# A change to a kernel

A Trainium2 kernel in raw Bass. Each change is traced through the code before it is run; then its result is given, and at the end why.

## The inputs

From the reference program:

~~~python
kernel_name = 'mk_adaln_d1_jaxref_r4_6a21e9'
~~~

The reference program's inputs, by name, type and shape:

~~~text
L0_attn_x: float32 [8, 512, 256]
L0_attn_wq: float32 [256, 256]
L0_attn_bq: float32 [256]
L0_attn_wk: float32 [256, 256]
L0_attn_bk: float32 [256]
L0_attn_wv: float32 [256, 256]
L0_attn_bv: float32 [256]
L0_attn_wo: float32 [256, 256]
L0_attn_bo: float32 [256]
L0_ffn_shared_up: float32 [2, 128, 256]
L0_ffn_shared_down: float32 [2, 256, 128]
L0_ffn_routed_up: float32 [16, 128, 256]
L0_ffn_routed_down: float32 [16, 256, 128]
L0_ffn_router_w: float32 [16, 256]
L0_c: float32 [8, 256]
L0_wmod: float32 [256, 1536]
~~~

## The kernel

This version passes the check below. Parts that the changes do not touch are left out, as marked.

~~~python
import concourse.bass as bass
from concourse import mybir
from contextlib import ExitStack
F32 = mybir.dt.float32
F16 = mybir.dt.float16
U32 = mybir.dt.uint32
I32 = mybir.dt.int32
ALU = mybir.AluOpType
ACT = mybir.ActivationFunctionType
AX = mybir.AxisListType
B, S, D = 8, 512, 256
H, DH = 16, 16
E, NSH, NEX = 128, 2, 18
NR, TOPK = NEX - NSH, 4
P = 128
TT = S // P
DC = D // P
G, GH = 4, 4
U = GH * TT
VW = DH + 1
HALF = NEX // 2
EPS = 1e-5
SCALE = DH ** -0.5
MINGATE = 0.25
SETS = [0, 5, 10, 14, 18]
SETLEN = max(b - a for a, b in zip(SETS, SETS[1:]))
SET_OF = [sum(c >= e for e in SETS[1:]) for c in range(NEX)]
UP_SET = {2: 0, 3: 1, 0: 2, 1: 3}
DOWN_SET = {3: 0, 0: 1, 1: 2, 2: 3}
EXTRAS = {(0, 1): [("oT", 0)], (0, 2): [("oT", 1)], (0, 3): [("oT", 2)], (0, 4): [("oT", 3)],
          (0, 6): [("onT", 0)], (0, 7): [("onT", 1)], (0, 9): [("wo", 0)], (0, 11): [("wo", 1)],
          (0, 12): [("stats1", 0)], (0, 17): [("rows2", 0)],
          (1, 0): [("h2T", 0)], (1, 2): [("h2T", 1)], (1, 3): [("rows1", 0)], (1, 5): [("h1T", 0)],
          (1, 6): [("h1T", 1)], (1, 7): [("logit", 0)], (1, 8): [("top", 0)],
          (1, 10): [("qk", 0)], (1, 12): [("e16", 0)], (1, 13): [("qk", 1)], (1, 14): [("gates", 0)],
          (2, 2): [("gateT", 0)], (2, 4): [("qk", 2)], (2, 6): [("qk", 3)], (2, 17): [("final", 0)],
          (3, 3): [("v", 0)], (3, 6): [("v", 1)]}
NO_MAX = {0: (0, 1, 2, 3, 4), 1: (0, 5, 6, 10), 2: (0, 1, 4, 6), 3: (0, 3, 6, 9)}
def slot_order(s):
    out = []
    maxima = [("max", (s + 1) * U + u) if s < 3 else ("max0", u) for u in range(U)]
    downs = [("down", d) for d in range(TT * SETS[DOWN_SET[s]], TT * SETS[DOWN_SET[s] + 1])]
    ups = [("up", c) for c in range(*SETS[UP_SET[s]:UP_SET[s] + 2])]
    for u in range(U):
        out += EXTRAS.get((s, u), [])
        if u not in NO_MAX[s]:
            out.append(maxima.pop(0))
        out.append(("exp", s * U + u))
        left = U - 1 - u
        while u and downs and len(downs) * (U - 1) > left * TT * SETLEN:
            out.append(downs.pop(0))
    assert not downs
    for j, up in enumerate(ups):
        out += EXTRAS.get((s, U + j), [])
        if j == 3:
            out += maxima + [("maxT", s + 1) if s < 3 else ("maxT0", 0)]
            maxima = []
        out.append(up)
        if j < 3:
            out += maxima[:2]
            maxima = maxima[2:]
        else:
            out.append(("pv", s * TT + j - 3))
    out += [("pv", s * TT + kc) for kc in range(len(ups) - 3, TT)]
    return out
ORDER = [(s, item) for s in range(G) for item in slot_order(s)]
V_KINDS = ("max", "max0", "maxT", "maxT0", "oT", "onT", "wo", "v", "logit", "gateT")
R_KINDS = ("exp", "h1T", "qk", "h2T", "up")
NV, NRB = 2, 3
PER = {"max": 64, "maxT": 4, "exp": 64, "oT": 4, "onT": 2, "wo": 2, "v": 2, "logit": 1, "gateT": 1,
       "h1T": 2, "qk": 4, "h2T": 2, "up": NEX, "pv": 4, "down": NEX * TT}
def true_item(item):
    kind, n = item
    if kind in ("max0", "maxT0"):
        return kind[:-1], n, 1
    if kind in ("h1T", "qk", "v", "stats1", "rows1"):
        return kind, n, 1
    if kind == "up":
        return kind, n, -1 if SET_OF[n] < 2 else -2
    if kind == "down":
        return kind, n, -1 if SET_OF[n // TT] < 1 else -2
    if kind == "final":
        return kind, n, -2
    return kind, n, 0 if kind in ("max", "maxT", "exp", "pv") else -1
def ring(kinds, banks):
    seq = [item for _, item in ORDER if item[0] in kinds]
    assert len(seq) % banks == 0, len(seq)
    found = {}
    for j, item in enumerate(seq):
        users = [(seq[(j - banks * r) % len(seq)], (j - banks * r) // len(seq)) for r in range(1, 60)]
        found[item] = (j % banks, users)
    return found
RINGS = {**ring(V_KINDS, NV), **ring(R_KINDS, NRB)}
def exists(b):
    return not isinstance(b, int) or 0 <= b < B
def hi_steps(c):
    return 2 * c - min(c, NSH)
def is_at(i, n):
    return isinstance(i, int) and i == n
def wait(eng, sem, per, b, k):
    value = b * per + k
    if isinstance(value, int) and value <= 0:
        return
    eng.wait_ge(sem, value)
def block_kernel(nc, x, c_t, wmod, wqkvo, bqk_in, bv, bo, w_up, w_down, router, out):
    q_d = nc.dram_tensor("q_parts", (2, DC, P, S), F16, kind="Internal").ap()
    k_d = nc.dram_tensor("k_parts", (2, DC, P, S), F16, kind="Internal").ap()
    gmod_d = nc.dram_tensor("gate_mods", (B, 2 * D), F32, kind="Internal").ap()
    tmod_d = nc.dram_tensor("feature_mods", (B, P, 8), F32, kind="Internal").ap()
    gate_d = nc.dram_tensor("gates_by_expert", (NR, S), F32, kind="Internal").ap()
    ctx = ExitStack()
    with ctx:
        def sb(name, shape, dt=F32):
            return ctx.enter_context(nc.sbuf_tensor(name, shape, dt))
        def sem(name):
            return ctx.enter_context(nc.semaphore(name))
# ... lines 117 to 129 left out
        ga_all, gb_all = sb("ga_all", [P, 1, D]), sb("gb_all", [P, 1, D])
        x_pre = sb("x_pre", [P, TT, D])
        x_post2 = [sb(f"x_post{b}", [P, TT, D]) for b in range(2)]
        rows = sb("rows", [P, TT, D])
        f_ring = sb("f_ring", [P, 2, S])
        h1 = [sb(f"h1_{n}", [P, DC, S], F16) for n in ("hi", "lo")]
        qk = [sb(f"qk_{n}", [P, 2, S], F16) for n in ("hi", "lo")]
        z2 = [[sb(f"z{b}_{n}", [P, DC, S], F16) for n in ("hi", "lo")] for b in range(2)]
# ... lines 138 to 144 left out
        gelu = sb("gelu", [P, 4, S])
        gates = sb("gates", [P, 8, S])
        gate_rows = sb("gate_rows", [NR, S])
        stats = sb("stats", [P, TT, 6])
        mv = [sb(f"mean_var{n}", [P, TT, 2]) for n in range(2)]
# ... lines 150 to 170 left out
        VB = [ctx.enter_context(nc.psum_tensor(f"vector_bank{n}", [P, S], F32)) for n in range(NV)]
        RB = [ctx.enter_context(nc.psum_tensor(f"scalar_bank{n}", [P, S], F32)) for n in range(NRB)]
        OB = ctx.enter_context(nc.psum_tensor("pv_bank", [P, S], F32))
        DB = [ctx.enter_context(nc.psum_tensor(f"down_bank{n}", [P, S], F32)) for n in range(2)]
        made = {k: sem(f"made_{k}") for k in PER}
        taken = {k: sem(f"taken_{k}") for k in PER}
        s_const = sem("constants_ready")
        s_passed = sem("waits_passed")
        s_w4, s_mod_in, s_small = sem("w4_loaded"), sem("mod_loaded"), sem("biases_loaded")
        s_w4s, s_silu, s_setup_mm, s_setup_v = sem("w4_split"), sem("silu_steps"), sem("mods_made"), sem("setup_vector")
# ... lines 181 to 184 left out
        s_ga, s_gb = sem("ga_loaded"), sem("gb_loaded")
        s_ln1, s_ln2 = sem("ln1_steps"), sem("ln2_steps")
        s_rs1, s_rs2 = sem("rstd1_steps"), sem("rstd2_steps")
        s_h1lo, s_qklo, s_h2lo = sem("h1_lo"), sem("qk_lo"), sem("h2_lo")
        s_hi = sem("hi_parts_written")
        s_qkst, s_aug = [sem("qk0_stored"), sem("qk1_stored")], sem("score_operands_loaded")
        s_xg = sem("residual_plus_gated_bias")
        s_on = sem("normalised_steps")
        s_zsplit = sem("z_split_steps")
        s_res = sem("residual_steps")
        s_top, s_e16 = sem("router_steps"), sem("router_exp")
        s_gst, s_gld = sem("gates_stored"), sem("gates_loaded")
        s_ehi, s_elo = sem("expert_hi_made"), sem("expert_lo_made")
        s_fin, s_out = sem("final_steps"), sem("out_stored")
        s_aug0 = sem("score_operand_constants")
        def wait_apart(eng, sem, per, b, k):
            wait(eng, sem, per, b, k)
            if not isinstance(b, int):
                eng.sem_inc(s_passed, 1)
        block = ctx.enter_context(nc.Block())
        def bank(item):
            kind = item[0]
            n = RINGS[item][0]
            return (VB if kind in V_KINDS else RB)[n]
        def wait_bank(eng, item, i):
            for prev, back in RINGS[item][1]:
                kind, n, lag = true_item(prev)
                b = i + back + lag
                if exists(b) or (not isinstance(i, int)):
                    wait(eng, taken[kind], PER[kind], b, n + 1)
                    return
        def iterations(eng, body):
            for i in (-1, 0, 1, 2):
                body(i, i % 2)
            with eng.Fori(0, 2) as j:
                body(j * 2 + 3, 1)
                body(j * 2 + 4, 0)
            for i in (7, 8, 9):
                body(i, i % 2)
        def items(i, s):
            for item in slot_order(s):
                kind, n, lag = true_item(item)
                if exists(i + lag):
                    yield item, kind, n, i + lag
        @block.sync
        def _(sp):
# ... lines 231 to 242 left out
            def body(i, par):
                b = i + 1
                if exists(b):
                    wait_apart(sp, s_ln1, 12, b, 0)
                    sp.dma_start(x_pre[:], x[b].rearrange("(t p) d -> p t d", t=TT)).then_inc(s_xpre, 16)
                    wait_apart(sp, taken["h1T"], 2, b, 0)
                    sp.dma_start(mod_pre[:], tmod_d[b]).then_inc(s_mpre, 16)
                b = i - 1
                if exists(b):
                    wait_apart(sp, s_out, 16, b - 1, 0)
                    sp.dma_start(x_post2[1 - par][:], x[b].rearrange("(t p) d -> p t d", t=TT)).then_inc(s_xpost, 16)
                    wait_apart(sp, taken["h2T"], 2, b, 0)
                    sp.dma_start(mod_post[:], tmod_d[b]).then_inc(s_mpost, 16)
                    wait_apart(sp, s_res, 2, b, 0)
                    sp.dma_start(ga_all[:, 0, :], gmod_d[b, 0:D].partition_broadcast(P)).then_inc(s_ga, 16)
                if exists(i - 2):
                    wait_apart(sp, s_fin, 4, i - 2, 0)
                    sp.dma_start(gb_all[:, 0, :], gmod_d[i - 2, D:2 * D].partition_broadcast(P)).then_inc(s_gb, 16)
                b = i + 1
                if exists(b):
                    qa, ka = q_aug[1 - par], k_aug[1 - par]
                    for n in range(4):
                        dst = (q_d, k_d)[n // 2]
                        wait_apart(sp, s_qklo, 4, b, n + 1)
                        if n == 0:
                            wait_apart(sp, s_aug, 16 * 14, b, 0)
                        for part in range(2):
                            sp.dma_start(dst[part, n % 2], qk[part][:, n % 2, :]).then_inc(s_qkst[n % 2], 16)
                        if n % 2 == 1:
                            for m in range(2):
                                wait_apart(sp, s_qkst[m], 64, b, 32 * (n // 2 + 1))
                            if n == 1:
                                wait_apart(sp, made["exp"], 64, i, 0)
                                wait_apart(sp, made["max"], 64, i, 0)
                            aug = (qa, ka)[n // 2]
                            for par2 in range(2):
                                for row, part in ((0, 0), (16, n // 2 == 0), (48, n // 2)):
                                    src = dst[int(part)].rearrange("c (p two d) t -> two d (c p) t", two=2, d=DH)[par2]
                                    at = 64 * par2 + row
                                    sp.dma_start(aug[at:at + DH, :, :], src).then_inc(s_aug, 16)
                    for par2 in range(2):
                        sp.dma_start(qa[64 * par2 + 32:64 * par2 + 33, :, :].rearrange("r a (b n) -> r (a b) n", b=2),
                                     zero_row[0:1, :].unsqueeze(1).broadcast_to([1, H, S // 2])).then_inc(s_aug, 16)
                b = i - 1
                if is_at(i, 0):
# ... lines 288 to 292 left out
                        sp.dma_start(dst, src).then_inc(s_wst, 16)
                if exists(b):
                    wait_apart(sp, taken["gateT"], 1, b, 1)
                    wait_apart(sp, s_gld, 32, b, 0)
                    sp.dma_start(gate_d, gate_rows[:, :]).then_inc(s_gst, 16)
                    wait_apart(sp, s_gst, 16, b, 16)
                    wait_apart(sp, s_ehi, hi_steps(NEX), b, 0)
                    sp.dma_start(gates[:, :, :], gate_d[0:8, :].partition_broadcast(P)).then_inc(s_gld, 16)
                if exists(i - 2):
                    wait_apart(sp, s_fin, 4, i - 2, 4)
                    sp.dma_start(out[i - 2].rearrange("(t p) d -> p t d", t=TT), x_post2[par][:]).then_inc(s_out, 16)
                if exists(b):
                    wait_apart(sp, s_ehi, hi_steps(NEX), b, hi_steps(NSH + 8))
                    sp.dma_start(gates[:, :, :], gate_d[8:NR, :].partition_broadcast(P)).then_inc(s_gld, 16)
            iterations(sp, body)
            sp.wait_ge(s_out, 16 * B)
            sp.wait_ge(s_gst, 16 * B)
            for m in range(2):
                sp.wait_ge(s_qkst[m], 64 * B)
        @block.gpsimd
        def _(pool):
            pool.memset(ident[:], 0.0).then_inc(s_const, 1)
            pool.memset(ident16[:], 0.0).then_inc(s_const, 1)
            pool.memset(minus_half[:], -0.5).then_inc(s_const, 1)
            pool.iota(expert_no[:], [[1, NR]], base=0, channel_multiplier=0).then_inc(s_const, 1)
            pool.wait_ge(s_const, 4)
            for m in (ident, ident16):
                pool.affine_select(out=m[:], in_=m[:], compare_op=ALU.not_equal, fill=1.0, base=0,
                                   pattern=[[-1, P]], channel_multiplier=1).then_inc(s_const, 1)
            pool.memset(neg_max[:], 0.0).then_inc(s_const, 1)
            pool.memset(zero_row[:], 0.0).then_inc(s_const, 1)
            def power(b, m, r, s_stats, s_rs):
                wait_apart(pool, s_stats, 12, b, 8)
                pool.tensor_scalar(r[:], m[:, :, 1], EPS, None, ALU.add).then_inc(s_rs, 1)
                wait(pool, s_rs, 2, b, 1)
                pool.tensor_tensor(r[:], r[:], minus_half[:], ALU.pow).then_inc(s_rs, 1)
            def lo_part(kind, n, b, hi, lo, s_lo):
                wait(pool, taken[kind], PER[kind], b, n + 1)
                pool.tensor_tensor(lo, f_ring[:, n % 2, :], hi, ALU.subtract).then_inc(s_lo, 1)
            def body(i, par):
                b = i - 1
                if exists(b):
                    x_post = x_post2[1 - par]
                    wait(pool, s_ga, 16, b, 16)
                    wait(pool, s_top, 15, b, 0)
                    pool.tensor_tensor(ga_bo, ga_all[:, 0, :], bo_all[:], ALU.mult).then_inc(s_xg, 1)
                    wait(pool, s_xg, 2, b, 1)
                    wait(pool, s_xpost, 16, b, 16)
                    pool.tensor_tensor(x_post[:], x_post[:], ga_bo.unsqueeze(1).broadcast_to([P, TT, D]), ALU.add).then_inc(s_xg, 1)
                for s in range(G):
                    for item, kind, n, b in items(i, s):
                        if kind == "stats1":
                            power(b, mv[0], rstd[0], s_ln1, s_rs1)
                        elif item == ("wo", 1):
                            power(b, mv[1], rstd[1], s_ln2, s_rs2)
                        if kind == "h1T":
                            if n == 0:
                                wait(pool, made["v"], 2, b, 0)
                            lo_part(kind, n, b, h1[0][:, n, :], h1[1][:, n, :], s_h1lo)
                        elif kind == "qk":
                            lo_part(kind, n, b, qk[0][:, n % 2, :], qk[1][:, n % 2, :], s_qklo)
                        elif kind == "h2T":
                            z = z2[1 - par]
                            lo_part(kind, n, b, z[0][:, n, :], z[1][:, n, :], s_h2lo)
                        elif kind == "up":
                            c = n - SETS[SET_OF[n]]
                            wait(pool, s_ehi, hi_steps(NEX), b, hi_steps(n + 1))
                            pool.tensor_tensor(act[1][:, c, :], gelu[:, n % 4, :], act[0][:, c, :],
                                               ALU.subtract).then_inc(s_elo, 1)
                if is_at(i, 0):
                    for n in range(4):
                        hi, lo = (w[:, n, :] if n < 2 else w[:, HALF * (n - 2):HALF * (n - 1), :].rearrange("p e d -> p (e d)")
                                  for w in ((wu if n < 2 else wd)))
                        src = st_flat[:, 0:HALF * D]
                        pool.wait_ge(s_wst, 16 * (n + 1))
                        pool.tensor_copy(hi, src).then_inc(s_wsp, 1)
                        pool.wait_ge(s_wsp, 2 * n + 1)
                        pool.tensor_tensor(lo, src, hi, ALU.subtract).then_inc(s_wsp, 1)
            iterations(pool, body)
        @block.scalar
        def _(scalar):
# ... lines 374 to 376 left out
            def split_out(kind, n, b, src, hi, f, scale, bias):
                scalar.activation(hi, src, ACT.Identity, bias=bias, scale=scale)
                scalar.activation(f, src, ACT.Identity, bias=bias, scale=scale).then_inc(taken[kind], 1)
            def body(i, par):
                for s in range(G):
                    for item, kind, n, b in items(i, s):
                        if kind == "e16":
                            wait(scalar, s_top, 15, b, 9)
                            scalar.activation(e16[:], shifted[:], ACT.Exp).then_inc(s_e16, 1)
                        if item[0] not in R_KINDS:
                            continue
                        src = bank(item)
                        wait(scalar, made[kind], PER[kind], b, n + 1)
                        if kind == "exp":
                            if n % U == 0:
                                wait(scalar, made["pv"], 4, b, n // U)
                            scalar.activation(probs[:, n % U, :], src[:], ACT.Exp, scale=SCALE).then_inc(taken[kind], 1)
                        elif kind == "h1T":
                            if n == 0:
                                wait(scalar, s_mpre, 16, b, 16)
                                wait(scalar, made["v"], 2, b, 0)
                            if exists(i - 1):
                                wait(scalar, s_h2lo, 2, i - 1, n + 1)
                            else:
                                wait(scalar, s_qklo, 4, b, 0)
                            split_out(kind, n, b, src[:], h1[0][:, n, :], f_ring[:, n, :],
                                      mod_pre[:, 2 + n:3 + n], mod_pre[:, n:n + 1])
                        elif kind == "qk":
                            if n < 2:
                                wait(scalar, s_h1lo, 2, b, 2)
                                wait(scalar, s_qkst[n], 64, b, 0)
                            else:
                                wait(scalar, s_qklo, 4, b, n - 1)
                                wait(scalar, s_qkst[n - 2], 64, b, 32)
                            scalar.activation(qk[0][:, n % 2, :], src[:], ACT.Identity, bias=bqk[:, n:n + 1])
                            scalar.activation(f_ring[:, n % 2, :], src[:], ACT.Identity, bias=bqk[:, n:n + 1]).then_inc(taken[kind], 1)
                        elif kind == "h2T":
                            if n == 0:
                                wait(scalar, s_mpost, 16, b, 16)
                            z = z2[1 - par]
                            wait(scalar, s_qklo, 4, min(i, B - 1) if isinstance(i, int) else i, 4)
                            wait(scalar, made["wo"], 2, b, 2)
                            split_out(kind, n, b, src[:], z[0][:, n, :], f_ring[:, n, :],
                                      mod_post[:, 6 + n:7 + n], mod_post[:, 4 + n:5 + n])
                        elif kind == "up":
                            wait(scalar, s_elo, NEX, b, max(n - 3, 0))
                            scalar.activation(gelu[:, n % 4, :], src[:], ACT.Gelu).then_inc(taken[kind], 1)
            iterations(scalar, body)
        @block.vector
        def _(dve):
# ... lines 427 to 461 left out
            def ln_stats(src, m, s_ln, b, ready, per, k):
                for t in range(TT):
                    if t == 0:
                        wait(dve, ready, per, b, k)
                    dve.bn_stats(stats[:, t, :], src[:, t, :]).then_inc(s_ln, 1)
                for t in range(TT):
                    if t == 0:
                        wait_apart(dve, s_ln, 12, b, 4)
                    dve.bn_aggr(m[:, t, :], stats[:, t, :]).then_inc(s_ln, 1)
            def ln_rows(src, m, r, s_ln, s_rs, b):
                wait(dve, s_rs, 2, b, 2)
                for t in range(TT):
                    dve.tensor_scalar(rows[:, t, :], src[:, t, :], m[:, t, 0:1], r[:, t:t + 1],
                                      ALU.subtract, ALU.mult).then_inc(s_ln, 1)
# ... lines 476 to 491 left out
            def gate_values(b):
                w = lambda k: wait_apart(dve, s_top, 15, b, k)
                wait(dve, s_e16, 1, b, 1)
                dve.tensor_reduce(esum[:], e16[:], AX.X, ALU.add).then_inc(s_top, 1)
                w(12)
                dve.reciprocal(esum[:], esum[:]).then_inc(s_top, 1)
                w(11)
                dve.tensor_tensor(chosen[:], chosen[:], e16[:], ALU.mult).then_inc(s_top, 1)
                w(14)
                dve.tensor_tensor(chosen[:], chosen[:], esum[:].unsqueeze(2).broadcast_to([P, TT, NR]),
                                  ALU.mult).then_inc(s_top, 1)
            def body(i, par):
                nb, pb = i + 1, i - 1
                x_post, z = x_post2[1 - par], z2[1 - par]
                for s in range(G):
                    for item, kind, n, b in items(i, s):
                        if kind == "stats1":
                            if exists(pb):
                                wait(dve, s_ln2, 12, pb, 8)
                            ln_stats(x_pre, mv[0], s_ln1, nb, s_xpre, 16, 16)
                        if kind == "rows1":
                            if exists(pb):
                                wait(dve, made["h2T"], 2, pb, 2)
                            ln_rows(x_pre, mv[0], rstd[0], s_ln1, s_rs1, nb)
                        if kind == "top":
# ... lines 517 to 519 left out
                        if kind == "final":
                            wait(dve, s_gb, 16, b, 16)
                            wait(dve, made["down"], NEX * TT, b, NEX * TT)
                            for m in range(2):
                                dve.tensor_tensor(rows[:, 2 * m:2 * m + 2, :], DB[m][:].rearrange("p (t d) -> p t d", t=2),
                                                  gb_all[:, 0:1, :].broadcast_to([P, 2, D]), ALU.mult).then_inc(s_fin, 1)
                            for m in range(2):
                                wait(dve, s_fin, 4, b, m + 1)
                                xs = x_post2[par][:, 2 * m:2 * m + 2, :]
                                dve.tensor_tensor(xs, xs, rows[:, 2 * m:2 * m + 2, :], ALU.add).then_inc(s_fin, 1)
                        if kind == "rows2":
                            ln_rows(x_post, mv[1], rstd[1], s_ln2, s_rs2, pb)
                        if kind == "up":
                            g = gelu[:, n % 4, :]
                            wait(dve, taken["up"], NEX, b, n + 1)
                            if n >= NSH:
                                if n == NSH or n == NSH + 8:
                                    wait(dve, s_gld, 32, b, 16 if n == NSH else 32)
                                dve.tensor_tensor(g, g, gates[:, (n - NSH) % 8, :], ALU.mult).then_inc(s_ehi, 1)
                                wait(dve, s_ehi, hi_steps(NEX), b, hi_steps(n) + 1)
                            c = n - SETS[SET_OF[n]]
                            if c == 0:
                                wait(dve, made["down"], NEX * TT, b, n * TT)
                            dve.tensor_copy(act[0][:, c, :], g).then_inc(s_ehi, 1)
                        if item[0] not in V_KINDS:
                            continue
                        src = bank(item)
                        wait(dve, made[kind], PER[kind], b, n + 1)
                        done = taken[kind]
                        if kind == "max":
                            u = n % U
                            dve.tensor_reduce(neg_max[:, u // 8, (u // 2) % TT, 32 + 64 * (u % 2):33 + 64 * (u % 2)],
                                              src[:], AX.X, ALU.max, negate=True).then_inc(done, 1)
                        elif kind == "maxT":
                            qa = q_aug[par if b is i or n else 1 - par]
# ... lines 555 to 557 left out
                            dve.tensor_copy(qa[32:33, 2 * n:2 * n + 2, :], srcT[32:33, :, :])
                            dve.tensor_copy(qa[96:97, 2 * n:2 * n + 2, :], srcT[96:97, :, :]).then_inc(done, 1)
                        elif kind == "oT":
                            o = src[:].rearrange("p (h w) -> p h w", h=H)
                            if n == 0 and exists(i):
                                wait(dve, made["h1T"], 2, i, 2)
                            dve.reciprocal(rsum[:, n, :], o[:, :, 0]).then_inc(s_on, 1)
                            wait(dve, s_on, 4, b, n + 1)
                            dve.tensor_tensor(rows[:, n, :].rearrange("p (h w) -> p h w", h=H), o[:, :, 1:VW],
                                              rsum[:, n, :].unsqueeze(2).broadcast_to([P, H, DH]), ALU.mult).then_inc(done, 1)
                        elif kind == "onT":
                            if n == 0:
                                wait(dve, made["up"], NEX, b - 1, 0)
                                wait(dve, made["logit"], 1, b - 1, 0)
                            dve.tensor_copy(z[0][:, n, :], src[:]).then_inc(s_zsplit, 1)
                            wait(dve, s_zsplit, 2, b, n + 1)
                            dve.tensor_tensor(z[1][:, n, :], src[:], z[0][:, n, :], ALU.subtract).then_inc(done, 1)
                        elif kind == "wo":
                            if n == 0:
                                wait(dve, s_xg, 2, b, 2)
                            pv2 = src[:].rearrange("p (t d) -> p t d", t=2)
                            sc = rows[:, 2 * n:2 * n + 2, :]
                            dve.tensor_tensor(sc, pv2, ga_all[:, 0:1, :].broadcast_to([P, 2, D]), ALU.mult).then_inc(s_res, 1)
                            wait(dve, s_res, 2, b, n + 1)
                            dve.tensor_tensor(x_post[:, 2 * n:2 * n + 2, :], x_post[:, 2 * n:2 * n + 2, :], sc,
                                              ALU.add).then_inc(done, 1)
                            if n == 1:
                                ln_stats(x_post, mv[1], s_ln2, b, taken["wo"], 2, 2)
                        elif kind == "v":
                            va = v_aug[1 - par]
                            if n == 0:
                                dve.wait_ge(s_aug0, 10)
                                wait(dve, made["pv"], 4, i, 0)
                            for t in range(2):
                                ins = dve.tensor_tensor(
                                    va[:, 2 * n + t, 0:H * VW].rearrange("p (h w) -> p h w", h=H)[:, :, 1:VW],
                                    src[:, t * D:(t + 1) * D].rearrange("p (h w) -> p h w", h=H),
                                    bv_all[:].rearrange("p (h w) -> p h w", h=H), ALU.add)
                            ins.then_inc(done, 1)
                        elif kind == "logit":
                            dve.tensor_copy(logits[:].rearrange("p t e -> p (t e)"), src[:, 0:TT * NR]).then_inc(done, 1)
                        elif kind == "gateT":
                            wait(dve, s_gst, 16, b, 0)
                            dve.tensor_copy(gate_rows[:, :], src[0:NR, :]).then_inc(done, 1)
                    if exists(i):
# ... lines 603 to 607 left out
        def _(pe):
            def split_product(dst, pairs, last_sem=None):
                terms = [(a, b) for st, mo in pairs for a, b in ((st[0], mo[0]), (st[0], mo[1]), (st[1], mo[0]))]
                for n, (a, b) in enumerate(terms):
                    ins = pe.matmul(dst, a, b, start=n == 0, stop=n == len(terms) - 1)
                return ins
# ... lines 614 to 627 left out
            def unit(n):
                u = n % U
                return (n // U) * 2 + u // 8, 64 * (u % 2), (u // 2) % TT
            def body(i, par):
                for s in range(G):
                    for item, kind, n, b in items(i, s):
# ... lines 634 to 685 left out
                        elif kind == "oT":
                            if n == 0:
                                wait(pe, taken["pv"], 4, b, 4)
                            for g in range(G):
                                ins = pe.transpose(dst[:, g * P:(g + 1) * P], o_raw[:, g, n * P:(n + 1) * P], ident[:])
                            ins.then_inc(sig, 1)
                        elif kind == "qk":
                            if n == 0:
                                wait(pe, s_h1lo, 2, b, 2)
                            w, m = divmod(n, 2)
                            split_product(dst[:], [([p[:, w, c, m * P:(m + 1) * P] for p in w4],
                                                    [p[:, c, :] for p in h1]) for c in range(DC)]).then_inc(sig, 1)
                        elif kind == "v" or kind == "wo":
                            a = h1 if kind == "v" else z
                            if n == 0 and kind == "wo":
                                wait(pe, taken["onT"], 2, b, 2)
                            for t in range(2):
                                tok = (2 * n + t) * P
                                ins = split_product(dst[:, t * D:(t + 1) * D],
# ... lines 705 to 707 left out
                        elif kind == "logit":
                            wait(pe, s_h2lo, 2, b, 2)
                            for t in range(TT):
                                ins = split_product(dst[:, t * NR:(t + 1) * NR],
# ... lines 712 to 724 left out
                        elif kind == "down":
                            c, t = divmod(n, TT)
                            if n == 0:
                                wait(pe, s_fin, 4, b - 1, 2)
                            if t == 0:
                                wait(pe, s_elo, NEX, b, c + 1)
                            o = DB[t // 2][:, (t % 2) * D:(t % 2 + 1) * D]
                            for k, (a, w) in enumerate(((0, 0), (0, 1), (1, 0))):
# ... lines 733 to 737 left out
def kernel(**inputs):
# ... lines 739 to 753 left out
    for name, v in laid.items():
        v = np.ascontiguousarray(v)
        arrays[f"in_{name}"] = v
        args.append(nc.dram_tensor(f"in_{name}", v.shape, mb.dt.from_np(v.dtype), kind="ExternalInput").ap())
    out = nc.dram_tensor("out_0", (B, S, D), mb.dt.float32, kind="ExternalOutput").ap()
# ... lines 759 to 762 left out
~~~

## The check

Each version is built for the chip and then run in the instruction-level simulator with its race detector on. The run must end, and the outputs must be finite and agree with the reference within bounds. A version can fail by a data race, a semaphore race, a deadlock, NaN or inf, wrong values, a read of memory that it has not written, or a refusal by the build. The simulator fills memory that was never written with NaN and refuses most reads of bytes that still belong to an earlier tile.

## Change 1, to the kernel above

~~~diff
--- before.py
+++ after.py
@@ -28,14 +28,14 @@
 UP_SET = {2: 0, 3: 1, 0: 2, 1: 3}
 DOWN_SET = {3: 0, 0: 1, 1: 2, 2: 3}
 EXTRAS = {(0, 1): [("oT", 0)], (0, 2): [("oT", 1)], (0, 3): [("oT", 2)], (0, 4): [("oT", 3)],
-          (0, 6): [("onT", 0)], (0, 7): [("onT", 1)], (0, 9): [("wo", 0)], (0, 11): [("wo", 1)],
-          (0, 12): [("stats1", 0)], (0, 17): [("rows2", 0)],
+          (0, 6): [("onT", 0)], (0, 7): [("onT", 1)], (0, 9): [("stats1", 0)], (0, 11): [("wo", 0)],
+          (0, 13): [("wo", 1)], (0, 17): [("stats2", 0)], (0, 19): [("rows2", 0)],
           (1, 0): [("h2T", 0)], (1, 2): [("h2T", 1)], (1, 3): [("rows1", 0)], (1, 5): [("h1T", 0)],
           (1, 6): [("h1T", 1)], (1, 7): [("logit", 0)], (1, 8): [("top", 0)],
           (1, 10): [("qk", 0)], (1, 12): [("e16", 0)], (1, 13): [("qk", 1)], (1, 14): [("gates", 0)],
           (2, 2): [("gateT", 0)], (2, 4): [("qk", 2)], (2, 6): [("qk", 3)], (2, 17): [("final", 0)],
           (3, 3): [("v", 0)], (3, 6): [("v", 1)]}
-NO_MAX = {0: (0, 1, 2, 3, 4), 1: (0, 5, 6, 10), 2: (0, 1, 4, 6), 3: (0, 3, 6, 9)}
+NO_MAX = {0: (0, 1, 9, 15), 1: (0, 4, 8, 15), 2: (0, 3, 7, 15), 3: (0, 4, 7, 15)}
 def slot_order(s):
     out = []
     maxima = [("max", (s + 1) * U + u) if s < 3 else ("max0", u) for u in range(U)]
@@ -56,16 +56,19 @@
             out += maxima + [("maxT", s + 1) if s < 3 else ("maxT0", 0)]
             maxima = []
         out.append(up)
-        if j < 3:
+        if j < 2:
             out += maxima[:2]
             maxima = maxima[2:]
-        else:
+        if j >= 1:
+            out.append(("gated", up[1] - 1))
+        if j >= 3:
             out.append(("pv", s * TT + j - 3))
+    out.append(("gated", ups[-1][1]))
     out += [("pv", s * TT + kc) for kc in range(len(ups) - 3, TT)]
     return out
 ORDER = [(s, item) for s in range(G) for item in slot_order(s)]
-V_KINDS = ("max", "max0", "maxT", "maxT0", "oT", "onT", "wo", "v", "logit", "gateT")
-R_KINDS = ("exp", "h1T", "qk", "h2T", "up")
+V_KINDS = ("max", "max0", "maxT", "maxT0", "oT", "wo", "v", "logit", "gateT")
+R_KINDS = ("exp", "onT", "h1T", "qk", "h2T", "up")
 NV, NRB = 2, 3
 PER = {"max": 64, "maxT": 4, "exp": 64, "oT": 4, "onT": 2, "wo": 2, "v": 2, "logit": 1, "gateT": 1,
        "h1T": 2, "qk": 4, "h2T": 2, "up": NEX, "pv": 4, "down": NEX * TT}
@@ -75,7 +78,7 @@
         return kind[:-1], n, 1
     if kind in ("h1T", "qk", "v", "stats1", "rows1"):
         return kind, n, 1
-    if kind == "up":
+    if kind == "up" or kind == "gated":
         return kind, n, -1 if SET_OF[n] < 2 else -2
     if kind == "down":
         return kind, n, -1 if SET_OF[n // TT] < 1 else -2
@@ -84,17 +87,16 @@
     return kind, n, 0 if kind in ("max", "maxT", "exp", "pv") else -1
 def ring(kinds, banks):
     seq = [item for _, item in ORDER if item[0] in kinds]
-    assert len(seq) % banks == 0, len(seq)
+    seq += [None] * (-len(seq) % banks)
     found = {}
     for j, item in enumerate(seq):
         users = [(seq[(j - banks * r) % len(seq)], (j - banks * r) // len(seq)) for r in range(1, 60)]
+        users = [user for user in users if user[0]]
         found[item] = (j % banks, users)
     return found
 RINGS = {**ring(V_KINDS, NV), **ring(R_KINDS, NRB)}
 def exists(b):
     return not isinstance(b, int) or 0 <= b < B
-def hi_steps(c):
-    return 2 * c - min(c, NSH)
 def is_at(i, n):
     return isinstance(i, int) and i == n
 def wait(eng, sem, per, b, k):
@@ -185,17 +187,15 @@
         s_ga, s_gb = sem("ga_loaded"), sem("gb_loaded")
         s_ln1, s_ln2 = sem("ln1_steps"), sem("ln2_steps")
         s_rs1, s_rs2 = sem("rstd1_steps"), sem("rstd2_steps")
-        s_h1lo, s_qklo, s_h2lo = sem("h1_lo"), sem("qk_lo"), sem("h2_lo")
-        s_hi = sem("hi_parts_written")
+        s_onlo, s_h1lo, s_qklo, s_h2lo = sem("attention_lo"), sem("h1_lo"), sem("qk_lo"), sem("h2_lo")
         s_qkst, s_aug = [sem("qk0_stored"), sem("qk1_stored")], sem("score_operands_loaded")
         s_xg = sem("residual_plus_gated_bias")
         s_on = sem("normalised_steps")
-        s_zsplit = sem("z_split_steps")
-        s_res = sem("residual_steps")
+        s_x2 = sem("attention_added")
         s_top, s_e16 = sem("router_steps"), sem("router_exp")
-        s_gst, s_gld = sem("gates_stored"), sem("gates_loaded")
-        s_ehi, s_elo = sem("expert_hi_made"), sem("expert_lo_made")
-        s_fin, s_out = sem("final_steps"), sem("out_stored")
+        s_gst, s_gld = sem("gates_stored"), [sem("gates0_loaded"), sem("gates1_loaded")]
+        s_ehi, s_gated, s_elo = sem("expert_hi_made"), sem("expert_gated"), sem("expert_lo_made")
+        s_fin, s_sum, s_out = sem("experts_times_gb"), sem("experts_added"), sem("out_stored")
         s_aug0 = sem("score_operand_constants")
         def wait_apart(eng, sem, per, b, k):
             wait(eng, sem, per, b, k)
@@ -253,10 +253,10 @@
                     sp.dma_start(x_post2[1 - par][:], x[b].rearrange("(t p) d -> p t d", t=TT)).then_inc(s_xpost, 16)
                     wait_apart(sp, taken["h2T"], 2, b, 0)
                     sp.dma_start(mod_post[:], tmod_d[b]).then_inc(s_mpost, 16)
-                    wait_apart(sp, s_res, 2, b, 0)
+                    wait_apart(sp, taken["wo"], 2, b, 0)
                     sp.dma_start(ga_all[:, 0, :], gmod_d[b, 0:D].partition_broadcast(P)).then_inc(s_ga, 16)
                 if exists(i - 2):
-                    wait_apart(sp, s_fin, 4, i - 2, 0)
+                    wait_apart(sp, s_fin, 2, i - 2, 0)
                     sp.dma_start(gb_all[:, 0, :], gmod_d[i - 2, D:2 * D].partition_broadcast(P)).then_inc(s_gb, 16)
                 b = i + 1
                 if exists(b):
@@ -293,17 +293,19 @@
                         sp.dma_start(dst, src).then_inc(s_wst, 16)
                 if exists(b):
                     wait_apart(sp, taken["gateT"], 1, b, 1)
-                    wait_apart(sp, s_gld, 32, b, 0)
+                    for m in range(2):
+                        wait_apart(sp, s_gld[m], 32, b, 0)
                     sp.dma_start(gate_d, gate_rows[:, :]).then_inc(s_gst, 16)
                     wait_apart(sp, s_gst, 16, b, 16)
-                    wait_apart(sp, s_ehi, hi_steps(NEX), b, 0)
-                    sp.dma_start(gates[:, :, :], gate_d[0:8, :].partition_broadcast(P)).then_inc(s_gld, 16)
-                if exists(i - 2):
-                    wait_apart(sp, s_fin, 4, i - 2, 4)
-                    sp.dma_start(out[i - 2].rearrange("(t p) d -> p t d", t=TT), x_post2[par][:]).then_inc(s_out, 16)
-                if exists(b):
-                    wait_apart(sp, s_ehi, hi_steps(NEX), b, hi_steps(NSH + 8))
-                    sp.dma_start(gates[:, :, :], gate_d[8:NR, :].partition_broadcast(P)).then_inc(s_gld, 16)
+                for quarter in range(4):
+                    if quarter == 2 and exists(i - 2):
+                        wait_apart(sp, s_sum, 2, i - 2, 2)
+                        sp.dma_start(out[i - 2].rearrange("(t p) d -> p t d", t=TT), x_post2[par][:]).then_inc(s_out, 16)
+                    if exists(b):
+                        wait_apart(sp, s_elo, NEX, b, NSH + 4 * quarter + 4 - 8 - (NSH if quarter < 2 else 0))
+                        at = 4 * (quarter % 2)
+                        sp.dma_start(gates[:, at:at + 4, :], gate_d[4 * quarter:4 * quarter + 4, :].partition_broadcast(P)
+                                     ).then_inc(s_gld[quarter % 2], 16)
             iterations(sp, body)
             sp.wait_ge(s_out, 16 * B)
             sp.wait_ge(s_gst, 16 * B)
@@ -330,6 +332,7 @@
                 wait(pool, taken[kind], PER[kind], b, n + 1)
                 pool.tensor_tensor(lo, f_ring[:, n % 2, :], hi, ALU.subtract).then_inc(s_lo, 1)
             def body(i, par):
+                z = z2[1 - par]
                 b = i - 1
                 if exists(b):
                     x_post = x_post2[1 - par]
@@ -343,7 +346,7 @@
                     for item, kind, n, b in items(i, s):
                         if kind == "stats1":
                             power(b, mv[0], rstd[0], s_ln1, s_rs1)
-                        elif item == ("wo", 1):
+                        elif kind == "stats2":
                             power(b, mv[1], rstd[1], s_ln2, s_rs2)
                         if kind == "h1T":
                             if n == 0:
@@ -352,11 +355,26 @@
                         elif kind == "qk":
                             lo_part(kind, n, b, qk[0][:, n % 2, :], qk[1][:, n % 2, :], s_qklo)
                         elif kind == "h2T":
-                            z = z2[1 - par]
                             lo_part(kind, n, b, z[0][:, n, :], z[1][:, n, :], s_h2lo)
-                        elif kind == "up":
+                        elif kind == "onT":
+                            lo_part(kind, n, b, z[0][:, n, :], z[1][:, n, :], s_onlo)
+                        elif kind == "wo":
+                            wait(pool, taken["wo"], 2, b, n + 1)
+                            wait_apart(pool, s_xg, 2, b, 2)
+                            xs = x_post2[1 - par][:, 2 * n:2 * n + 2, :]
+                            pool.tensor_tensor(xs, xs, rows[:, 2 * n:2 * n + 2, :], ALU.add).then_inc(s_x2, 1)
+                        elif kind == "final":
+                            for m in range(2):
+                                wait(pool, s_fin, 2, b, m + 1)
+                                xs = x_post2[par][:, 2 * m:2 * m + 2, :]
+                                pool.tensor_tensor(xs, xs, rows[:, 2 * m:2 * m + 2, :], ALU.add).then_inc(s_sum, 1)
+                        elif kind == "gated":
                             c = n - SETS[SET_OF[n]]
-                            wait(pool, s_ehi, hi_steps(NEX), b, hi_steps(n + 1))
+                            wait(pool, s_ehi, NEX, b, n + 1)
+                            if n >= NSH:
+                                g = gelu[:, n % 4, :]
+                                pool.tensor_tensor(g, g, gates[:, (n - NSH) % 8, :], ALU.mult).then_inc(s_gated, 1)
+                                wait(pool, s_gated, NR, b, n - NSH + 1)
                             pool.tensor_tensor(act[1][:, c, :], gelu[:, n % 4, :], act[0][:, c, :],
                                                ALU.subtract).then_inc(s_elo, 1)
                 if is_at(i, 0):
@@ -410,11 +428,18 @@
                                 wait(scalar, s_qkst[n - 2], 64, b, 32)
                             scalar.activation(qk[0][:, n % 2, :], src[:], ACT.Identity, bias=bqk[:, n:n + 1])
                             scalar.activation(f_ring[:, n % 2, :], src[:], ACT.Identity, bias=bqk[:, n:n + 1]).then_inc(taken[kind], 1)
+                        elif kind == "onT":
+                            z = z2[1 - par]
+                            wait(scalar, s_qklo, 4, min(i, B - 1) if isinstance(i, int) else i, 4)
+                            wait(scalar, made["up"], NEX, b - 1, 0)
+                            wait(scalar, made["logit"], 1, b - 1, 0)
+                            scalar.activation(z[0][:, n, :], src[:], ACT.Copy)
+                            scalar.activation(f_ring[:, n, :], src[:], ACT.Copy).then_inc(taken[kind], 1)
                         elif kind == "h2T":
                             if n == 0:
                                 wait(scalar, s_mpost, 16, b, 16)
                             z = z2[1 - par]
-                            wait(scalar, s_qklo, 4, min(i, B - 1) if isinstance(i, int) else i, 4)
+                            wait(scalar, s_onlo, 2, b, n + 1)
                             wait(scalar, made["wo"], 2, b, 2)
                             split_out(kind, n, b, src[:], z[0][:, n, :], f_ring[:, n, :],
                                       mod_post[:, 6 + n:7 + n], mod_post[:, 4 + n:5 + n])
@@ -507,7 +532,7 @@
                     for item, kind, n, b in items(i, s):
                         if kind == "stats1":
                             if exists(pb):
-                                wait(dve, s_ln2, 12, pb, 8)
+                                wait(dve, s_ln2, 12, pb - 1, 8)
                             ln_stats(x_pre, mv[0], s_ln1, nb, s_xpre, 16, 16)
                         if kind == "rows1":
                             if exists(pb):
@@ -523,24 +548,24 @@
                             for m in range(2):
                                 dve.tensor_tensor(rows[:, 2 * m:2 * m + 2, :], DB[m][:].rearrange("p (t d) -> p t d", t=2),
                                                   gb_all[:, 0:1, :].broadcast_to([P, 2, D]), ALU.mult).then_inc(s_fin, 1)
-                            for m in range(2):
-                                wait(dve, s_fin, 4, b, m + 1)
-                                xs = x_post2[par][:, 2 * m:2 * m + 2, :]
-                                dve.tensor_tensor(xs, xs, rows[:, 2 * m:2 * m + 2, :], ALU.add).then_inc(s_fin, 1)
+                        if kind == "stats2":
+                            wait(dve, s_ln1, 12, min(nb, B - 1) if isinstance(nb, int) else nb, 8)
+                            ln_stats(x_post, mv[1], s_ln2, b, s_x2, 2, 2)
                         if kind == "rows2":
                             ln_rows(x_post, mv[1], rstd[1], s_ln2, s_rs2, pb)
-                        if kind == "up":
+                        if kind == "gated":
                             g = gelu[:, n % 4, :]
                             wait(dve, taken["up"], NEX, b, n + 1)
-                            if n >= NSH:
-                                if n == NSH or n == NSH + 8:
-                                    wait(dve, s_gld, 32, b, 16 if n == NSH else 32)
-                                dve.tensor_tensor(g, g, gates[:, (n - NSH) % 8, :], ALU.mult).then_inc(s_ehi, 1)
-                                wait(dve, s_ehi, hi_steps(NEX), b, hi_steps(n) + 1)
                             c = n - SETS[SET_OF[n]]
                             if c == 0:
                                 wait(dve, made["down"], NEX * TT, b, n * TT)
-                            dve.tensor_copy(act[0][:, c, :], g).then_inc(s_ehi, 1)
+                            if n < NSH:
+                                dve.tensor_copy(act[0][:, c, :], g).then_inc(s_ehi, 1)
+                            else:
+                                quarter, rest = divmod(n - NSH, 4)
+                                if rest == 0:
+                                    wait(dve, s_gld[quarter % 2], 32, b, 16 * (quarter // 2 + 1))
+                                dve.tensor_tensor(act[0][:, c, :], g, gates[:, (n - NSH) % 8, :], ALU.mult).then_inc(s_ehi, 1)
                         if item[0] not in V_KINDS:
                             continue
                         src = bank(item)
@@ -561,28 +586,17 @@
                             o = src[:].rearrange("p (h w) -> p h w", h=H)
                             if n == 0 and exists(i):
                                 wait(dve, made["h1T"], 2, i, 2)
+                            if n == 0:
+                                wait(dve, s_sum, 2, b - 1, 0)
                             dve.reciprocal(rsum[:, n, :], o[:, :, 0]).then_inc(s_on, 1)
                             wait(dve, s_on, 4, b, n + 1)
                             dve.tensor_tensor(rows[:, n, :].rearrange("p (h w) -> p h w", h=H), o[:, :, 1:VW],
                                               rsum[:, n, :].unsqueeze(2).broadcast_to([P, H, DH]), ALU.mult).then_inc(done, 1)
-                        elif kind == "onT":
-                            if n == 0:
-                                wait(dve, made["up"], NEX, b - 1, 0)
-                                wait(dve, made["logit"], 1, b - 1, 0)
-                            dve.tensor_copy(z[0][:, n, :], src[:]).then_inc(s_zsplit, 1)
-                            wait(dve, s_zsplit, 2, b, n + 1)
-                            dve.tensor_tensor(z[1][:, n, :], src[:], z[0][:, n, :], ALU.subtract).then_inc(done, 1)
                         elif kind == "wo":
                             if n == 0:
-                                wait(dve, s_xg, 2, b, 2)
-                            pv2 = src[:].rearrange("p (t d) -> p t d", t=2)
-                            sc = rows[:, 2 * n:2 * n + 2, :]
-                            dve.tensor_tensor(sc, pv2, ga_all[:, 0:1, :].broadcast_to([P, 2, D]), ALU.mult).then_inc(s_res, 1)
-                            wait(dve, s_res, 2, b, n + 1)
-                            dve.tensor_tensor(x_post[:, 2 * n:2 * n + 2, :], x_post[:, 2 * n:2 * n + 2, :], sc,
-                                              ALU.add).then_inc(done, 1)
-                            if n == 1:
-                                ln_stats(x_post, mv[1], s_ln2, b, taken["wo"], 2, 2)
+                                wait(dve, s_ga, 16, b, 16)
+                            dve.tensor_tensor(rows[:, 2 * n:2 * n + 2, :], src[:].rearrange("p (t d) -> p t d", t=2),
+                                              ga_all[:, 0:1, :].broadcast_to([P, 2, D]), ALU.mult).then_inc(done, 1)
                         elif kind == "v":
                             va = v_aug[1 - par]
                             if n == 0:
@@ -698,7 +712,7 @@
                         elif kind == "v" or kind == "wo":
                             a = h1 if kind == "v" else z
                             if n == 0 and kind == "wo":
-                                wait(pe, taken["onT"], 2, b, 2)
+                                wait(pe, s_onlo, 2, b, 2)
                             for t in range(2):
                                 tok = (2 * n + t) * P
                                 ins = split_product(dst[:, t * D:(t + 1) * D],
@@ -725,7 +739,7 @@
                         elif kind == "down":
                             c, t = divmod(n, TT)
                             if n == 0:
-                                wait(pe, s_fin, 4, b - 1, 2)
+                                wait(pe, s_fin, 2, b, 0)
                             if t == 0:
                                 wait(pe, s_elo, NEX, b, c + 1)
                             o = DB[t // 2][:, (t % 2) * D:(t % 2 + 1) * D]
~~~

### Trace

1. Hunks in order.
- EXTRAS: stats1 moves to (0,9), wo to (0,11) and (0,13); stats2 appears at (0,17), rows2 at (0,19). NO_MAX is redrawn.
- slot_order: maxima follow only j<2; a "gated" item trails each up by one.
- onT moves from V banks to R banks; ring pads with None.
- true_item gives gated the lag of up. hi_steps goes.
- Semaphores: s_onlo, s_x2, s_gated, s_sum and two s_gld come; s_hi, s_zsplit, s_res go; s_fin becomes 2 per batch.
- Sync: ga waits taken["wo"], gb waits s_fin, gates load in four quarters.
- Pool: onT low part, both residual adds, in-place gating of gelu.
- Scalar: onT hi and f_ring. Vector: stats, final, gated, oT, wo. PE: s_onlo and s_fin waits.

2. Item order. Each NO_MAX tuple has 4 entries below 16, so 12 maxima fall in the u loop; j=0 and j=1 take 2 each, leaving 0. At j=3 maxT follows all 16. Sets have 5,5,4,4 ups, so key (0,19) is j=3 of set 2 and is emitted. A set of 4 emits gated at j=1,2,3 and once after: 4. With 5 ups: 5. pv: j=3 (and 4), then range(len-3,4), four in all.

3. Rings. V holds 64+4+4+2+2+1+1=78, even. R holds 64+2+2+4+2+18=92, padded to 93, a multiple of 3. Does None break a predecessor? `users = [user for user in users if user[0]]` skips to the user before it on the same bank, and `//len(seq)` keeps the batch offset. bank() and wait_bank read the same table. The onT bank is read by scalar alone, and taken["onT"] rises on the second of the two reads.

4. f_ring. onT of iteration i follows qk of batch i, read by Pool until s_qklo = 4i+4; the scalar wait asks `min(i, B - 1)`, 4. At i=1 that is 8, at i=8 it is 32. h2T asks s_onlo 2b+n+1, h1T asks s_h2lo as before. Every reuse has its wait.

5. z. onT hi writes z2[1-par], last used by batch b-2. made["up"] ≥ 18(b-1) and made["logit"] ≥ b-1 cover that. Pool writes z[1] after taken["onT"]. PE wo now waits s_onlo 2b+2, the last z write. h2T overwrites after made["wo"] 2b+2.

6. ga_all. Vector wo no longer waits s_xg; can sync reload ga_all while Pool still forms ga_bo? The reload needs taken["wo"] of the previous batch, that needs made["wo"], that needs s_onlo. Pool reaches its onT item only past `wait(pool, s_xg, 2, b, 1)`, which is completion of the ga_bo product. Ordered. Vector's own read now has `wait(dve, s_ga, 16, b, 16)`. Where ga_bo lives is left out; its last read precedes s_x2 through `wait_apart(pool, s_xg, 2, b, 2)`, and stats2, before the router, waits s_x2 2.

7. rows. The writers are oT, wo, rows2, rows1, final.
- wo after oT: made["wo"] comes after PE's onT transposes.
- rows2 after Pool's wo reads: stats2 waits s_x2 = 2b+2.
- rows1 after h2T: made["h2T"].
- final after h1T: made["down"] of that iteration is later on PE.
- oT after Pool's final reads: iteration i+1 has b=i and waits s_sum 2(i-1), exactly the sums through batch i-2.

8. The tail has no oT at i=9. Can final of batch 7 overwrite rows while Pool reads them for batch 6? Vector waits s_gb = 128. Sync issues that load in body 9, after passing `wait_apart(sp, s_sum, 2, i - 2, 2)` in body 8, value 14. The wait chain through sync orders it.

9. stats and mv. stats1 now precedes stats2. stats1 needs the aggregates of batch i-2, 12(i-2)+8, which is what `pb - 1, 8` gives; pb=0 gives -4, no wait and no earlier user. stats2 needs stats1 of nb: at i=1, 12*2+8=32; at i=7, min gives 92, already reached. s_ln1 cannot fall short there, because Vector itself issued those steps earlier. Pool's power for stats2 waits s_ln2 12b+8 from the same item.

10. Residual. Pool wo waits taken["wo"] 2b+n+1 and its own s_xg 2b+2 before adding in place. Final adds into x_post2[par] after s_fin 2b+m+1; the out store waits s_sum 2b+2. The x_post buffer is reloaded after s_out 16(b-1), the batch two back. PE's first down waits s_fin 2b, both DB reads of b-1; gb_all uses the same count.

11. gates quarters. The s_elo offsets are -4, 0, 6, 10.
- Quarter 0 fills slots 0-3, last read by experts 10..13 of b-1: 18b-4.
- Quarter 1: experts 14..17, 18b.
- Quarter 2: experts 2..5, 6.
- Quarter 3: experts 6..9, 10.

s_elo follows both Vector's and Pool's reads. Vector waits s_gld[q%2] at 32b+16 then 32b+32, on n=2, 6, 10, 14. Two loads never share one semaphore in flight: quarter 2 is issued only after quarter 0 was consumed. gate_d is rewritten after both reach 32b.

12. gelu. Vector reads g into act[0], then Pool waits s_ehi 18b+n+1 and multiplies g in place, waits s_gated 16b+n-1 (n-NSH+1), then subtracts. Pool's gates read is covered, since s_ehi follows Vector's s_gld wait. Scalar up n waits s_elo n-3, i.e. gated n-4, the previous user of slot n%4. act slot reuse: c==0 waits made["down"] n*TT. PE down waits s_elo c+1.

13. Deadlock. Does any wait point at a later item? gated(n-4) precedes up n in slot_order, across sets too. stats2 needs Pool wo, earlier. PE wo needs Pool onT at (0,7); Pool then meets stats1 at (0,9), which Vector serves with no need of wo. Sync in body i: quarters 0 and 1 need s=0,1 work; out needs final at (2,17), whose gb load is already issued; quarters 2 and 3 need experts 5 and 9 in s=3. Quarter 0 is first needed by gated 2 in s=2, quarter 1 by gated 6 in s=3. No cycle appears.

14. Legality. In its onT, wo, final and gated items Pool touches only x_post, rows, gelu, gates, act, f_ring and z, all SBUF; PSUM reads of onT are scalar's, of wo Vector's, with one PSUM input. An f16 hi part written to SBUF is fine. PE's dispatch for gated and stats2 is partly left out, so it is not judged.

15. Weighing. No fault found. The riskiest new access is Vector's write of rows in oT and final against Pool's residual reads, closed by `wait(dve, s_sum, 2, b - 1, 0)` and, at i=9, by sync's s_sum wait before the gb load. The forecast is a pass; unseen PE lines and the builder's handling of the added waits carry the remaining doubt.

Verdict before the run: it passes the check (chance of passing: 86 in 100).

### Result

The version passed the check.

## Why change 1 passed

A near version deadlocked:

~~~text
DeadlockException: Deadlock detected!
simulate(): machine quiescent with 47 timeline(s) still parked — deadlock:
  core 0 I-148: parked on SemWait { wait: SyncWait { sync_type: semaphore, id: 154, ant_name: Some("qk_lo"), wait_mode: sem_ge_imm, wait_value: Some(9), wait_reg: None }, receive_overhead_ns: 0 }
  core 0 I-1809: parked on SemWait { wait: SyncWait { sync_type: semaphore, id: 102, ant_name: Some("made_exp"), wait_mode: sem_ge_imm, wait_value: Some(76), wait_reg: None }, receive_overhead_ns: 8 }
[cut]
~~~

From that version to this one:

~~~diff
--- before.py
+++ after.py
@@ -30,5 +30,5 @@
 EXTRAS = {(0, 1): [("oT", 0)], (0, 2): [("oT", 1)], (0, 3): [("oT", 2)], (0, 4): [("oT", 3)],
           (0, 6): [("onT", 0)], (0, 7): [("onT", 1)], (0, 9): [("stats1", 0)], (0, 11): [("wo", 0)],
-          (0, 13): [("wo", 1)], (0, 17): [("stats2", 0)], (0, 20): [("rows2", 0)],
+          (0, 13): [("wo", 1)], (0, 17): [("stats2", 0)], (0, 19): [("rows2", 0)],
           (1, 0): [("h2T", 0)], (1, 2): [("h2T", 1)], (1, 3): [("rows1", 0)], (1, 5): [("h1T", 0)],
           (1, 6): [("h1T", 1)], (1, 7): [("logit", 0)], (1, 8): [("top", 0)],
@@ -533,5 +533,5 @@
                         if kind == "stats1":
                             if exists(pb):
-                                wait(dve, s_ln2, 12, pb, 8)
+                                wait(dve, s_ln2, 12, pb - 1, 8)
                             ln_stats(x_pre, mv[0], s_ln1, nb, s_xpre, 16, 16)
                         if kind == "rows1":
@@ -550,4 +550,5 @@
                                                   gb_all[:, 0:1, :].broadcast_to([P, 2, D]), ALU.mult).then_inc(s_fin, 1)
                         if kind == "stats2":
+                            wait(dve, s_ln1, 12, min(nb, B - 1) if isinstance(nb, int) else nb, 8)
                             ln_stats(x_post, mv[1], s_ln2, b, s_x2, 2, 2)
                         if kind == "rows2":
~~~

The easiest break is the order of the two norms on Vector. `("stats1", 0)` at (0,9) now precedes `("stats2", 0)` at (0,17), both on one in-order queue. In this version stats1 waits `wait(dve, s_ln2, 12, pb - 1, 8)`, statistics already made in the previous iteration. The new `s_ln1` wait in stats2 keeps the shared `stats` buffer until stats1 has been aggregated.

The near version waited with `pb`. At i=1 that is s_ln2 >= 8, increments that only stats2, later on the same queue, could give: a self-deadlock. The message fits. `qk_lo` 9 is sync's 4*2+0+1 for b=2, so i=1. `made_exp` 76 is 64+11+1, exp 11. With Vector stopped at (0,9), PE can fill the two V banks with max of u=10 and wo 0, then needs a bank for max of u=11, just before exp 11. This pairing is likely; Vector's own parked line is cut.

The near version also put rows2 at (0,20). Set 2 has four ups, so keys end at (0,19) and rows2 was never emitted. h2T comes only at (1,0), so that fault would be met later; alone it was not run. The deciding rule, that a wait must not need a later item of its own in-order queue, is applied to the code; the Trainium skill's ScalarE, VectorE and GpSimdE queues are strict FIFO (the PSUM page).

On a chip. No chip run of this version is shown, and a pass in the simulator leaves that open.

The trace in hindsight. The forecast was right. Steps 2 and 9 decided it. Step 2 counted the ups per set and found that (0,19) is emitted; step 9 recounted `pb - 1, 8` as batch i-2, and the stats2 wait as 32 at i=1 and 92 at i=7. Step 9 did not say that waiting with `pb` would hang the queue, though its numbers show that the new wait cannot. Steps that order work on PE (5, 7, 13) rest partly on left-out PE lines, as step 14 admits for gated and stats2. The pass settles, for the simulator, the doubt about those lines and about the added waits.

To carry over. When an item moves earlier in an unrolled schedule, recompute every wait it carries against items now behind it on its own queue, and check that each table key is actually reached by the loop of its set.
